# A change to a kernel

A Trainium2 kernel in raw Bass. Each change is traced through the code before it is run; then its result is given, and at the end why.

## The inputs

From the reference program:

~~~python
kernel_name = 'mk_perceiver_d1_seqx_r4_c587e0'
~~~

The reference program's inputs, by name, type and shape:

~~~text
x: float32 [4, 256, 256]
ctx_1024: float32 [4, 4096, 256]
L0_xattn_w_sim: float32 [768]
L0_xattn_b_sim: float32 [1]
L0_xattn_W_qv: float32 [1024, 256]
L0_xattn_b_qv: float32 [256]
L0_attn_Wq: float32 [256, 1024]
L0_attn_Wkv: float32 [256, 2048]
L0_attn_Wo: float32 [1024, 256]
L0_attn_bo: float32 [256]
L0_attn_rel_emb: float32 [32, 16]
L0_ffn_proj_w: float32 [8, 256]
L0_ffn_proj_b: float32 [8]
L0_ffn_expert_bias: float32 [8]
L0_ffn_fc1_w: float32 [8, 512, 256]
L0_ffn_fc1_b: float32 [8, 512]
L0_ffn_fc2_w: float32 [8, 256, 512]
L0_ffn_fc2_b: float32 [8, 256]
L0_ffn_sh1_w: float32 [1024, 256]
L0_ffn_sh1_b: float32 [1024]
L0_ffn_sh2_w: float32 [256, 1024]
L0_ffn_sh2_b: float32 [256]
~~~

## The kernel

This version passes the check below. Parts that the changes do not touch are left out, as marked.

~~~python
from contextlib import ExitStack
import numpy as np
import concourse.bass as bass
from concourse import mybir
F32 = mybir.dt.float32
R32 = mybir.dt.float32r
U32 = mybir.dt.uint32
ALU = mybir.AluOpType
ACT = mybir.ActivationFunctionType
AX = mybir.AxisListType
RMAX = bass.bass_isa.ReduceOp.max
RADD = bass.bass_isa.ReduceOp.add
P = 128
B, N, D = 4, 256, 256
TOK = B * N
TT = TOK // P
# ... lines 17 to 28 left out
BUCKETS, SPAN = 32, 512
E, EH, SH = 8, 512, 1024
CAP = -(-TOK * 2 * 5 // (E * 4))
GW = 2 * N - P
def wait_at(eng, sem, base, per, const, least=0):
    if isinstance(base, int):
        if base * per + const > 0:
            eng.wait_ge(sem, base * per + const)
    else:
        assert least * per + const > 0
        eng.wait_ge(sem, base * per + const)
def carry(eng, passed):
    eng.sem_inc(passed, 1)
class Mem:
    def __init__(self, nc, ctx, stage):
        self.nc, self.ctx, self.stage, self.sems = nc, ctx, stage, []
    def sb(self, name, shape, dt=F32):
        return self.ctx.enter_context(self.nc.sbuf_tensor(f"{self.stage}_{name}", shape, dt))
    def psum(self, name, shape, dt=F32):
        return self.ctx.enter_context(self.nc.psum_tensor(f"{self.stage}_{name}", shape, dt))
    def sem(self, name):
        self.sems.append(self.nc.alloc_semaphore(f"{self.stage}_{name}"))
        return self.sems[-1]
# ... lines 52 to 55 left out
def stage_norm1(nc, g, dram):
    with ExitStack() as ctx:
# ... lines 58 to 66 left out
        oh_in, rel_in, table_done = m.sem("oh_in"), m.sem("rel_in"), m.sem("table_done")
        x_in = [m.sem(f"x_in{i}") for i in range(2)]
        ident_ok, half_ok, stats_ok, mv_ok, var_ok = (m.sem(n) for n in ("ident_ok", "half_ok", "stats_ok", "mv_ok", "var_ok"))
        rstd_ok, e_ok, turned, eT_ok = (m.sem(n) for n in ("rstd_ok", "e_ok", "turned", "eT_ok"))
        with nc.Block() as block:
            @block.sync
            def _(sp):
# ... lines 74 to 86 left out
            def _(pool):
# ... lines 88 to 101 left out
            def _(dve):
# ... lines 103 to 110 left out
                dve.tensor_scalar(var[:, :], mv[:, :, 1], EPS, None, ALU.add).then_inc(var_ok, 1)
                dve.wait_ge(rstd_ok, 1)
                for t in range(TT):
                    dve.tensor_scalar(g.e[:, t, :], g.x[:, t, :], mv[:, t, 0:1], rstd[:, t:t + 1],
                                      ALU.subtract, ALU.mult).then_inc(e_ok, 1)
            @block.tensor
            def _(pe):
# ... lines 118 to 129 left out
            def _(act):
                act.wait_ge(table_done, 1)
                act.mul(g.table[:, :], pB[0:H, :], DH ** 0.5).then_inc(g.table_ok, 1)
# ... lines 133 to 140 left out
def stage_cross(nc, g, dram):
    with ExitStack() as ctx:
# ... lines 143 to 162 left out
        s = {n: m.sem(n) for n in names}
# ... lines 164 to 175 left out
        with nc.Block() as block:
            @block.sync
            def _(sp):
# ... lines 179 to 188 left out
                sp.dma_start(dram["bias_table"].rearrange("q h (r c) -> (q h) r c", c=SPAN),
                             g.table[:, :].unsqueeze(1).broadcast_to([H, P, SPAN])).then_inc(g.table_out, 16)
                sp.wait_ge(g.table_out, 16)
            @block.tensor
            def _(pe):
# ... lines 194 to 233 left out
            def _(act):
# ... lines 235 to 278 left out
            def _(pool):
# ... lines 280 to 302 left out
            def _(dve):
                def make_q(b, nxt):
                    if nxt:
                        wait_at(dve, s["ql_ok"], b, 1, nxt)
                    for kt in range(KT):
                        ins = dve.tensor_scalar(q_raw[:, kt, :], g.eT[:, b + nxt, kt, :], g.wcol[:, kt, 2:3],
                                                g.wcol[:, kt, 1:2], ALU.mult, ALU.add)
# ... lines 310 to 314 left out
                def join(b, part_no):
                    def link(ins, step):
                        ins.then_inc(s["join"], 1)
                        wait_at(dve, s["join"], b, JOIN, step)
                    cols = bass.ds(b * (IT * CS), IT * CS)
                    if part_no == -2:
                        top = g.rowmax[:, bass.ds(b * IT, IT)]
                        mx = maxes[:, cols].rearrange("p (t c) -> p t c", c=CS)
                        link(dve.tensor_reduce(top, mx, AX.X, ALU.max), 1)
                        dve.tensor_tensor(below[:, :, :], mx, top.unsqueeze(2).broadcast_to([P, IT, CS]),
                                          ALU.subtract).then_inc(s["below_ok"], 1)
                    elif part_no == -1:
                        wait_at(dve, s["w8_ok"], b, 1, 1)
                        link(dve.tensor_tensor(wl[:, :, :], w8[:, :, :],
                                               sums[:, cols].rearrange("p (t c) -> p t c", c=CS), ALU.mult), 2)
                        link(dve.tensor_reduce(total[:, :], wl[:, :, :], AX.X, ALU.add), 3)
                        link(dve.reciprocal(rtotal[:, :], total[:, :]), 4)
                        link(dve.tensor_tensor(wn[:, :, :], w8[:, :, :],
                                               rtotal[:, :].unsqueeze(2).broadcast_to([P, IT, CS]), ALU.mult), 5)
                    else:
                        c = part_no
                        for it in range(IT):
                            acc = g.hq[:, b * IT + it, :]
                            if c == 0:
                                ins = dve.tensor_scalar(acc, part[:, it, c, :], wn[:, it, c:c + 1], None, ALU.mult)
                            else:
                                ins = dve.scalar_tensor_tensor(out=acc, in0=part[:, it, c, :], scalar=wn[:, it, c:c + 1],
                                                               in1=acc, op0=ALU.mult, op1=ALU.add)
                        link(ins, 6 + c)
                JOIN = 5 + CS
                def slot(b, k, last_batch):
# ... lines 346 to 359 left out
                    if k >= 2 and k % 2 == 0 and not (last_batch and k - 2 >= SLOTS):
# ... lines 361 to 364 left out
                        dve.reduce_max(maxes[:, bass.ds(col, 1)], pS[:, it, :], AX.X).then_inc(s["maxed"], 1)
                        wait_at(dve, s["maxed"], b, SLOTS // 2, n + 1)
                        dve.tensor_scalar(negmax[:, bass.ds(col, 1)], maxes[:, bass.ds(col, 1)], -1.0, None,
                                          ALU.mult).then_inc(s["neg_ok"], 1)
# ... lines 369 to 380 left out
                for t in range(TT):
                    dve.tensor_tensor_reduce(junk[:, t % 2, :], g.e[:, t, :], g.w1row[:, :], 1.0, 0.0, ALU.mult, ALU.add,
# ... lines 383 to 387 left out
def stage_mix(nc, g, dram):
    with ExitStack() as ctx:
# ... lines 390 to 411 left out
        s = {n: m.sem(n) for n in names}
        with nc.Block() as block:
            @block.sync
            def _(sp):
                sp.dma_start(bq[:, :], dram["b_qv"][None, :].broadcast_to([P, D])).then_inc(s["bq_in"], 16)
            @block.gpsimd
            def _(pool):
# ... lines 419 to 424 left out
                pool.tensor_tensor(g.x[:, :, :], g.x[:, :, :], bq[:, :].unsqueeze(1).broadcast_to([P, TT, D]),
                                   ALU.add).then_inc(s["x_ok"], 1)
# ... lines 427 to 440 left out
            def _(pe):
# ... lines 442 to 493 left out
            def _(act):
# ... lines 495 to 513 left out
            def _(dve):
                steps = [0]
                def link(ins):
                    steps[0] += 1
                    ins.then_inc(s["chain"], 1)
                    dve.wait_ge(s["chain"], steps[0])
                dve.scalar_tensor_tensor(out=rm[:, :], in0=g.rowmax[:, :], scalar=g.bsim[:, 0:1], in1=g.ew1[:, :],
                                         op0=ALU.add, op1=ALU.add).then_inc(s["rm_ok"], 1)
# ... lines 522 to 524 left out
                link(dve.tensor_reduce(bmax[:, :], pairs(rmall), AX.X, ALU.max))
                dve.tensor_tensor(pairs(below), pairs(rm), over(bmax), ALU.subtract).then_inc(s["below_ok"], 1)
                dve.wait_ge(s["wxall_ok"], 1)
                link(dve.tensor_reduce(bsum[:, :], pairs(wxall), AX.X, ALU.add))
                link(dve.reciprocal(brec[:, :], bsum[:, :]))
                dve.tensor_tensor(pairs(wnorm), pairs(wx), over(brec), ALU.mult).then_inc(s["wnorm_ok"], 1)
# ... lines 531 to 533 left out
                def hq_parts(b):
# ... lines 535 to 537 left out
                    dve.tensor_tensor(eh_raw[:, b, :, :], pN[:, b, :, :], g.eT[:, b, :, :], ALU.mult).then_inc(s["eh_raw_ok"], 1)
# ... lines 539 to 542 left out
                def weights(b):
                    for kt in range(KT):
                        ins = dve.scalar_tensor_tensor(out=w14_raw[:, b, kt, :], in0=g.wqv[:, 3 * KT + kt, :],
                                                       scalar=hcT[:, kt, b:b + 1], in1=g.wqv[:, kt, :],
                                                       op0=ALU.mult, op1=ALU.add)
                    ins.then_inc(s["w14_raw_ok"], 1)
                def normalise(b):
                    for it in range(IT):
                        dve.wait_ge(s["mixed"], b * IT + it + 1)
                        tile = g.x[:, b * IT + it, :]
                        dve.tensor_tensor(tile, tile, pX[it][:, 0:D], ALU.add).then_inc(s["x1_ok"], 1)
# ... lines 554 to 561 left out
                    dve.tensor_scalar(var[:, b * IT:(b + 1) * IT], mv[:, b * IT:(b + 1) * IT, 1], EPS, None,
                                      ALU.add).then_inc(s["var_ok"], 1)
                    dve.wait_ge(s["rstd_ok"], b + 1)
                    for t in tiles:
                        dve.tensor_scalar(n2[:, t, :], g.x[:, t, :], mv[:, t, 0:1], rstd[:, t:t + 1],
                                          ALU.subtract, ALU.mult).then_inc(s["n2_ok"], 1)
# ... lines 568 to 592 left out
def stage_values(nc, g, dram):
    with ExitStack() as ctx:
# ... lines 595 to 600 left out
        s = {n: m.sem(n) for n in names}
        wv_in = [m.sem(f"wv_in{i}") for i in range(2)]
        with nc.Block() as block:
            @block.sync
            def _(sp):
# ... lines 606 to 615 left out
            def _(pe):
# ... lines 617 to 627 left out
            def _(act):
# ... lines 629 to 637 left out
            def _(dve):
# ... lines 639 to 648 left out
            def _(pool):
                pool.wait_ge(s["bo_in"], 16)
                pool.tensor_tensor(g.x[:, :, :], g.x[:, :, :], bo[:, :].unsqueeze(1).broadcast_to([P, TT, D]),
                                   ALU.add).then_inc(s["bo_ok"], 1)
        g.used.append(m)
def stage_heads(nc, g, dram):
    with ExitStack() as ctx:
# ... lines 656 to 661 left out
        qk = [[(m.sb(f"{c}h{i}", [P, TOK], R32), m.sb(f"{c}l{i}", [P, TOK], R32)) for c in "qk"] for i in range(2)]
# ... lines 663 to 669 left out
        s = {n: m.sem(n) for n in names}
        bias_in = [m.sem(f"bias_in{i}") for i in range(2)]
# ... lines 672 to 683 left out
        with nc.Block() as block:
            @block.sync
            def _(sp):
# ... lines 687 to 703 left out
            def _(pe):
# ... lines 705 to 749 left out
                for _ in range(2):
                    pe.sem_inc(s["ol_ok"], 1)
# ... lines 752 to 755 left out
            def _(act):
# ... lines 757 to 805 left out
            def _(pool):
# ... lines 807 to 816 left out
                def slot(i, k, last):
                    if k >= 1 and not (last and k - 1 >= UB):
# ... lines 819 to 821 left out
                        for a in range(2 * IT):
                            ins = pool.tensor_scalar(prob[u % 2][:, a, :], prob[u % 2][:, a, :],
                                                     recip[:, u % 2, a:a + 1], 1.0, ALU.mult, ALU.mult)
# ... lines 825 to 834 left out
            def _(dve):
# ... lines 836 to 840 left out
                def slot(i, k, last):
                    if k >= 1 and not (last and (k - 1) // B + 1 >= 2):
                        low_of_qk(i, (k - 1) // B + 1, (k - 1) % B)
                    if not (last and k >= UB):
# ... lines 845 to 850 left out
                        for h in range(2):
                            for it in range(IT):
                                a = h * IT + it
                                ins = dve.tensor_tensor_reduce(
                                    prob[k % 2][:, a, :], pS[:, a, :], bias[par][:, h, P - it * P:P - it * P + N],
                                    -DH ** -0.5, 3.0e38, ALU.add, ALU.min, negmax[:, k % 2, a:a + 1])
# ... lines 857 to 866 left out
                    if k >= 3 and not (last and k - 3 >= UB):
# ... lines 868 to 870 left out
                        for h in range(2):
                            o = [a[h * DH:(h + 1) * DH, i * 2 + pair, b * N:(b + 1) * N] for a in g.oT]
                            ins = dve.tensor_tensor(o[1], pO[u % 2][0:DH, h, :], o[0].bitcast(F32), ALU.subtract)
# ... lines 874 to 878 left out
def stage_out(nc, g, dram):
    with ExitStack() as ctx:
# ... lines 881 to 886 left out
        zeros = m.sb("zeros", [P, CAP * D // P])
# ... lines 888 to 892 left out
        s = {n: m.sem(n) for n in names}
        wo_in = [m.sem(f"wo_in{i}") for i in range(4)]
        PPP = PAIRS // 4
        with nc.Block() as block:
            @block.sync
            def _(sp):
# ... lines 899 to 910 left out
                for e in range(E):
                    sp.dma_start(dram["places"][e, 0:CAP, :].rearrange("c d -> (c d)").rearrange("(p n) -> p n", p=P),
# ... lines 913 to 915 left out
            def _(pool):
# ... lines 917 to 933 left out
            def _(pe):
# ... lines 935 to 956 left out
            def _(act):
# ... lines 958 to 973 left out
            def _(dve):
# ... lines 975 to 982 left out
                def normalise(t):
                    dve.wait_ge(s["rstd_ok"], t + 1)
                    dve.tensor_scalar(g.n3[:, t, :], g.x[:, t, :], mv[:, t, 0:1], rstd[:, t:t + 1],
                                      ALU.subtract, ALU.mult).then_inc(s["n3_ok"], 1)
# ... lines 987 to 991 left out
                for t in range(TT):
                    dve.wait_ge(s["mixed"], t + 1)
                    dve.tensor_tensor(g.x[:, t, :], g.x[:, t, :], pX[t % 3][:, 0:D], ALU.add).then_inc(s["x_ok"], 1)
# ... lines 995 to 999 left out
                    dve.tensor_scalar(var[:, t:t + 1], mv[:, t, 1:2], EPS, None, ALU.add).then_inc(s["var_ok"], 1)
# ... lines 1001 to 1007 left out
def stage_ffn(nc, g, dram):
    with ExitStack() as ctx:
        m = Mem(nc, ctx, "ffn")
        HALVES = 2
        TOKH = TOK // HALVES
        pH = [m.psum(f"pH{i}", [P, 512]) for i in range(2)]
        pR = [m.psum(f"pR{i}", [P, TOK]) for i in range(2)]
        pY = [m.psum(f"pY{i}", [P, 512]) for i in range(2)]
        sh1, sh2 = g.sh1, g.sh2
        zT = g.sh1_raw[0:E, 0, :]
        h_raw = m.sb("h_raw", [P, 4, TOKH])
        h = (g.oT[0][:, :, 0:TOKH], g.oT[0][:, :, TOKH:TOK])
        iota_i, iota_f = m.sb("iota_i", [P, E], mybir.dt.int32), m.sb("iota_f", [P, E])
        earlier = m.sb("earlier", [P, P])
        sig, top8 = m.sb("sig", [P, TT, E]), m.sb("top8", [P, TT, 8])
        pr = m.sb("pr", [P, TT, E])
        col = {n: m.sb(n, [P, TT]) for n in ("smax", "rmax", "psum_", "rsum", "two", "rtwo")}
        idx8 = m.sb("idx8", [P, TT, 8], U32)
        eidx, w2 = m.sb("eidx", [P, TT, 2]), m.sb("w2", [P, TT, 2])
        hot, hotw = m.sb("hot", [P, TT, 2, E]), m.sb("hotw", [P, TT, 2, E])
# ... lines 1028 to 1042 stand in the diff
        rows_of = [min(P, CAP - r * P) for r in range(RT)]
        pXT = pR[0][:, :].rearrange("p (k c) -> p k c", k=KT)
        up_raw = [me.sb(f"up_raw{i}", [P, KT, EH]) for i in range(2)]
        down_raw = [me.sb(f"down_raw{i}", [P, HT, D]) for i in range(2)]
        halves = g.oT[1][:, :, :].rearrange("p a (b c) -> p (a b) c", c=EH)
        up = [[halves[:, KT * (2 * i + j):KT * (2 * i + j + 1), :] for j in range(2)] for i in range(2)]
        quarters = g.oT[1][:, :, :].rearrange("p a (b c) -> p (a b) c", c=D)
        down = [[quarters[:, HT * (4 + 2 * i + j):HT * (5 + 2 * i + j), :] for j in range(2)] for i in range(2)]
        b2 = me.sb("b2", [P, E, D])
        rows = [g.sh2_raw[:, RT * i:RT * (i + 1), :] for i in range(2)]
        xT = [a[:, :, 0:CAP] for a in sh1]
        flat = g.oT[0][:, :, :].rearrange("p a b -> p (a b)")
        eh = [[flat[:, (2 * i + j) * HT * CAP:(2 * i + j + 1) * HT * CAP].rearrange("p (h c) -> p h c", h=HT)
               for j in range(2)] for i in range(2)]
        eh_raw = [a.rearrange("p a b -> p (a b)")[:, 0:HT * CAP].rearrange("p (h c) -> p h c", h=HT)
                  for a in (h_raw[:, :, :], g.n3[:, :, :])]
        y = [junk[i][:, 0:RT * D].rearrange("p (r d) -> p r d", r=RT) for i in range(2)]
        back = [g.sh1_raw[:, :, :].rearrange("p a (b d) -> p (a b) d", d=D), g.sh2_raw[:, :, :]]
        names = ("turned", "xTh_ok", "xTl_ok", "w1h_ok", "w1l_ok", "w2h_ok", "w2l_ok", "h_done", "gelu_ok", "hh_ok",
                 "hl_ok", "y_done", "y_ok", "sum_ok", "result_out")
# ... lines 1063 to 1069 stand in the diff
        def experts(one):
            def run(eng):
                for par in range(2):
                    one(0, par, E)
                with eng.Fori(1, LAST) as i:
                    for par in range(2):
                        one(i, par, E)
                for par in range(2):
                    one(LAST, par, 1 - par)
            return run
        with nc.Block() as block:
            @block.sync
            def _(sp):
                def weights1(e, i):
                    sp.dma_start(up_raw[i][:, :, :], dram["fc1"][e]).then_inc(w1_in[i], 16)
                def weights2(e, i):
                    sp.dma_start(down_raw[i][:, :, :], dram["fc2"][e]).then_inc(w2_in[i], 16)
                def places(e, i):
                    part = dram["places"][e]
                    sp.dma_start(rows[i][:, 0:RT - 1, :],
                                 part[0:(RT - 1) * P, :].rearrange("(r p) d -> p r d", p=P)).then_inc(rows_in[i], 16)
                    sp.dma_start(rows[i][0:rows_of[-1], RT - 1, :], part[(RT - 1) * P:CAP, :]).then_inc(rows_in[i], 16)
                for i in range(2):
                    weights1(i, i)
                    weights2(i, i)
                sp.dma_start(b2[:, :, :], dram["fc2_b"][None, :, :].broadcast_to([P, E, D])).then_inc(b2_in, 16)
                sp.wait_ge(g.scattered, 16 * 2 * TT)
                for i in range(2):
                    places(i, i)
                def store(i, e):
                    at(sp, q["y_ok"], i, 2 * RT, RT * (e + 1))
                    carry(sp, g.sp_passed)
                    out, p = dram["results"][i * 2 + e], e % 2
# ... lines 1103 to 1108 stand in the diff
                        carry(sp, g.sp_passed)
                        weights1(i * 2 + (par + 2), par)
                        at(sp, q["w2l_ok"], i, 2, par + 1)
                        carry(sp, g.sp_passed)
                        weights2(i * 2 + (par + 2), par)
                        at(sp, q["turned"], i, 2, par + 1)
                        carry(sp, g.sp_passed)
                        places(i * 2 + (par + 2), par)
                    if not isinstance(i, int) or i + par > 0:
                        store(i, par - 1)
# ... lines 1119 to 1125 stand in the diff
            def _(pool):
                pool.iota(iota_i[:, :], pattern=[[1, E]], base=0, channel_multiplier=0).then_inc(s["iota_ok"], 1)
                pool.memset(earlier[:, :], 1.0).then_inc(s["tri_ok"], 1)
                pool.wait_ge(s["tri_ok"], 1)
                pool.affine_select(out=earlier[:, :], in_=earlier[:, :], compare_op=ALU.is_gt, fill=0.0, base=0,
                                   pattern=[[-1, P]], channel_multiplier=1).then_inc(s["tri_ok"], 1)
                pool.wait_ge(g.shb2_in, 16)
                pool.tensor_tensor(g.x[:, :, :], g.x[:, :, :], g.shb2[:, :].unsqueeze(1).broadcast_to([P, TT, D]),
                                   ALU.add).then_inc(s["xb_ok"], 1)
                def low_of_h(u):
                    pool.wait_ge(s["hh_ok"], u + 1)
                    pool.tensor_tensor(h[1][:, u % MT, :], h_raw[:, u % 4, :], h[0][:, u % MT, :].bitcast(F32),
                                       ALU.subtract).then_inc(s["hl_ok"], 1)
                def low_of_w(i, e):
                    at(pool, q["w1h_ok"], i, 2, e + 1)
                    p = e % 2
                    pool.tensor_tensor(up[p][1][:, :, :], up_raw[p][:, :, :], up[p][0][:, :, :].bitcast(F32),
                                       ALU.subtract).then_inc(q["w1l_ok"], 1)
# ... lines 1144 to 1158 stand in the diff
                def one(i, par, left):
                    if left > 1:
# ... lines 1161 to 1175 stand in the diff
                    u = half * MT + mt
                    if u >= 2:
                        pe.wait_ge(s["gelu_ok"], u - 1)
                    for kt in range(KT):
                        mm = three_passes(pe, pH[u % 2][:, :], [a[:, kt, mt * P:(mt + 1) * P] for a in sh1],
                                          [a[:, kt, half * TOKH:(half + 1) * TOKH] for a in g.nT], kt == 0, kt == KT - 1)
                    mm.then_inc(s["h_done"], 1)
                def shared(t):
                    if t % 4 == 0:
                        pe.wait_ge(s["hl_ok"], MT if t == 0 else POOL_H)
                        if t:
                            pe.wait_ge(s["hl2_ok"], HALVES * MT - POOL_H)
                    if t >= 2:
                        pe.wait_ge(s["y_ok"], t - 1)
                    for mt in range(MT):
                        mm = three_passes(pe, pY[t % 2][:, 0:D], [a[:, mt, t % 4 * P:(t % 4 + 1) * P] for a in h],
                                          [a[:, mt, :] for a in sh2], mt == 0, mt == MT - 1)
                    mm.then_inc(s["y_done"], 1)
                def pick(u):
                    t, k = u // 2, u % 2
                    if u >= 2:
                        pe.wait_ge(s["ranked"], u - 1)
# ... lines 1198 to 1238 left out
                for mt in range(MT):
# ... lines 1240 to 1244 left out
                def turn(i, e):
                    at(pe, rows_in[e % 2], i, 32, 32 * (e // 2 + 1))
                    at(pe, q["xTl_ok"], i, 2, e)
                    for kt in range(KT):
                        for r in range(RT):
                            n = rows_of[r]
# ... lines 1251 to 1253 left out
                def layer1(i, e):
                    at(pe, q["w1l_ok"], i, 2, e + 1)
                    at(pe, q["xTl_ok"], i, 2, e + 1)
                    for ht in range(HT):
                        at(pe, q["gelu_ok"], i, 2 * HT, e * HT + ht - 1)
                        for kt in range(KT):
                            mm = three_passes(pe, pH[ht % 2][:, 0:CAP], [a[:, kt, ht * P:(ht + 1) * P] for a in up[e % 2]],
                                              [a[:, kt, :] for a in xT], kt == 0, kt == KT - 1)
                        mm.then_inc(q["h_done"], 1)
                def layer2(i, par):
                    at(pe, q["w2l_ok"], i, 2, par + 1)
                    at(pe, q["hl_ok"], i, 2, par + 1)
                    for r in range(RT):
                        n = rows_of[r]
                        c = par * RT + r
                        at(pe, q["y_ok"], i, 2 * RT, max(c - 1, 0))
# ... lines 1270 to 1272 left out
                        mm.then_inc(q["y_done"], 1)
# ... lines 1274 to 1279 left out
                pe.wait_ge(s["ranked"], 2 * TT)
                pe.wait_ge(s["gelu_ok"], HALVES * MT)
                turn(0, 0)
                layer1(0, 0)
                turn(0, 1)
                pe.wait_ge(s["y_ok"], TT)
                experts(one)(pe)
            @block.scalar
            def _(act):
                act.wait_ge(g.gateb_in, 16)
                act.wait_ge(s["gated"], 1)
                act.activation(zT, pR[0][0:E, :], ACT.Identity, bias=g.gate_b[:, 0:1]).then_inc(s["zT_ok"], 1)
                act.wait_ge(g.b1_in, 32)
# ... lines 1293 to 1299 stand in the diff
                    if u >= MT:
                        act.wait_ge(s["y_done"], 4)
                    act.activation(h[0][:, u % MT, :], h_raw[:, u % 4, :], ACT.Copy).then_inc(s["hh_ok"], 1)
                act.wait_ge(s["z_turned"], 1)
                act.activation(sig[:, :, :], pR[1][:, 0:TT * E].rearrange("p (t e) -> p t e", e=E), ACT.Exp,
                               scale=-1.0).then_inc(s["neg_ok"], 1)
                for u in range(4):
                    gelu(u)
                act.wait_ge(s["own_turned"], 1)
                act.wait_ge(s["blank_ok"], 4)
# ... lines 1310 to 1313 left out
                def high_of_w1(i, e):
                    at(act, w1_in[e % 2], i, 16, 16 * (e // 2 + 1))
                    at(act, q["h_done"], i, 2 * HT, HT * (e - 1))
                    act.activation(up[e % 2][0][:, :, :], up_raw[e % 2][:, :, :], ACT.Copy).then_inc(q["w1h_ok"], 1)
                def high_of_w2(i, e):
                    at(act, w2_in[e % 2], i, 16, 16 * (e // 2 + 1))
                    at(act, q["y_done"], i, 2 * RT, RT * (e - 1))
                    act.activation(down[e % 2][0][:, :, :], down_raw[e % 2][:, :, :], ACT.Copy).then_inc(q["w2h_ok"], 1)
                def high_of_x(i, e):
                    at(act, q["turned"], i, 2, e + 1)
                    at(act, q["h_done"], i, 2 * HT, HT * e)
                    act.activation(xT[0][:, :, :], pXT[:, :, 0:CAP], ACT.Copy).then_inc(q["xTh_ok"], 1)
                for u in range(4, HALVES * MT):
                    gelu(u)
                    if u % MT == 5:
                        high_of_w1(0, u // MT)
                    if u % MT == 7:
                        high_of_w2(0, u // MT)
                def gelu_e(i, e):
                    at(act, q["hl_ok"], i, 2, e - 1)
                    for ht in range(HT):
                        at(act, q["h_done"], i, 2 * HT, e * HT + ht + 1)
                        act.activation(eh_raw[e % 2][:, ht, :], pH[ht % 2][:, 0:CAP], ACT.Gelu,
                                       bias=g.b1[:, bass.ds(i * (2 * HT) + (e * HT + ht), 1)]).then_inc(q["gelu_ok"], 1)
                def high_of_h(i, e):
                    at(act, q["gelu_ok"], i, 2 * HT, (e + 1) * HT)
                    at(act, q["y_done"], i, 2 * RT, RT * (e - 1))
                    act.activation(eh[e % 2][0][:, :, :], eh_raw[e % 2][:, :, :], ACT.Copy).then_inc(q["hh_ok"], 1)
# ... lines 1342 to 1357 left out
            def _(dve):
                steps = [0]
                def link(ins):
                    steps[0] += 1
                    ins.then_inc(s["chain"], 1)
                    dve.wait_ge(s["chain"], steps[0])
# ... lines 1364 to 1366 left out
                link(dve.tensor_copy(iota_f[:, :], iota_i[:, :]))
                some = g.ident[:, :].unsqueeze(1).broadcast_to([P, TT, P])
                for table in (ownT[0][:, :], ownT[1][:, :], hotT[:, 0, :], hotT[:, 1, :]):
                    dve.tensor_tensor(table.rearrange("p (t c) -> p t c", c=P), some, some,
                                      ALU.subtract).then_inc(s["blank_ok"], 1)
                dve.wait_ge(s["neg_ok"], 1)
                link(dve.tensor_scalar(sig[:, :, :], sig[:, :, :], 1.0, None, ALU.add))
                link(dve.reciprocal(sig[:, :, :], sig[:, :, :]))
                dve.wait_ge(g.ebias_in, 16)
                link(dve.tensor_tensor(sig[:, :, :], sig[:, :, :], g.ebias[:, :].unsqueeze(1).broadcast_to([P, TT, E]), ALU.add))
                link(dve.tensor_scalar(sig[:, :, :], sig[:, :, :], 1e-12, None, ALU.max))
                link(dve.tensor_reduce(col["smax"][:, :], sig[:, :, :], AX.X, ALU.max))
                link(dve.reciprocal(col["rmax"][:, :], col["smax"][:, :]))
                link(dve.tensor_tensor(pr[:, :, :], sig[:, :, :], wide(col["rmax"][:, :], E), ALU.mult))
                link(dve.tensor_reduce(col["psum_"][:, :], pr[:, :, :], AX.X, ALU.add))
                link(dve.reciprocal(col["rsum"][:, :], col["psum_"][:, :]))
                link(dve.tensor_tensor(pr[:, :, :], pr[:, :, :], wide(col["rsum"][:, :], E), ALU.mult))
                for t in range(TT):
                    ins = dve.max(top8[:, t, :], pr[:, t, :])
                link(ins)
                for t in range(TT):
                    ins = dve.max_index(out=idx8[:, t, :], in_max=top8[:, t, :], in_values=pr[:, t, :])
                link(ins)
                link(dve.tensor_copy(eidx[:, :, :], idx8[:, :, 0:2]))
                link(dve.tensor_tensor(col["two"][:, :], top8[:, :, 0], top8[:, :, 1], ALU.add))
                link(dve.tensor_scalar(col["two"][:, :], col["two"][:, :], 1e-12, None, ALU.max))
                link(dve.reciprocal(col["rtwo"][:, :], col["two"][:, :]))
                link(dve.tensor_tensor(w2[:, :, :], top8[:, :, 0:2], wide(col["rtwo"][:, :], 2), ALU.mult))
                for k in range(2):
                    ins = dve.tensor_tensor(hot[:, :, k, :], iota_f[:, :].unsqueeze(1).broadcast_to([P, TT, E]),
                                            wide(eidx[:, :, k], E), ALU.is_equal)
                link(ins)
                for k in range(2):
                    ins = dve.tensor_tensor(hotw[:, :, k, :], hot[:, :, k, :], wide(w2[:, :, k], E), ALU.mult)
                link(ins)
                link(dve.tensor_tensor(any_[:, :, :], hot[:, :, 0, :], hot[:, :, 1, :], ALU.add))
                link(dve.tensor_tensor(own[:, :, :], hotw[:, :, 0, :], hotw[:, :, 1, :], ALU.add))
                dve.scalar_tensor_tensor(out=own2[:, :, :], in0=any_[:, :, :], scalar=-1.0, in1=own[:, :, :],
                                         op0=ALU.add, op1=ALU.add).then_inc(s["own_ok"], 1)
# ... lines 1406 to 1409 left out
                def rank_pair(u):
                    t, k = u // 2, u % 2
                    dve.wait_ge(s["picked"], u + 1)
                    mine = w2[:, t, k:k + 1]
                    if u >= 2:
                        dve.wait_ge(s["ranked"], u - 1)
                    if t:
                        dve.tensor_scalar(junk[k][:, 0:t * P], pR[u % 2][:, 0:t * P], mine, None, ALU.is_ge, ALU.add,
                                          accum_out=counts[:, t, k, 0:1])
                    dve.tensor_scalar(junk[k][:, t * P:TOK], pR[u % 2][:, t * P:TOK], mine, None, ALU.is_gt, ALU.add,
                                      accum_out=counts[:, t, k, 1:2])
                    dve.scalar_tensor_tensor(out=junk[k][:, TOK:TOK + P], in0=pR[u % 2][:, t * P:(t + 1) * P], scalar=mine,
                                             in1=earlier[:, :], op0=ALU.is_equal, op1=ALU.mult,
                                             accum_out=counts[:, t, k, 2:3]).then_inc(s["ranked"], 1)
                def add_shared(t):
# ... lines 1425 to 1455 stand in the diff
                    at(dve, q["xTh_ok"], i, 2, e + 1)
                    dve.tensor_tensor(xT[1][:, :, :], pXT[:, :, 0:CAP], xT[0][:, :, :].bitcast(F32),
                                      ALU.subtract).then_inc(q["xTl_ok"], 1)
                def low_of_h(i, e):
                    at(dve, q["hh_ok"], i, 2, e + 1)
                    dve.tensor_tensor(eh[e % 2][1][:, :, :], eh_raw[e % 2][:, :, :], eh[e % 2][0][:, :, :].bitcast(F32),
                                      ALU.subtract).then_inc(q["hl_ok"], 1)
                def rows_out(i, par):
                    dve.wait_ge(b2_in, 16)
                    at(dve, y_out[par], i, 32, 0)
                    for r in range(RT):
                        n = rows_of[r]
                        at(dve, q["y_done"], i, 2 * RT, par * RT + r + 1)
                        dve.tensor_tensor(y[par][0:n, r, :], pY[(par * RT + r) % 2][0:n, 0:D], b2[0:n, bass.ds(i * 2 + par, 1), :].rearrange("p a d -> p (a d)"),
                                          ALU.add).then_inc(q["y_ok"], 1)
                def one(i, par, left):
                    if left > 1:
                        low_of_x(i, par + 2)
                    rows_out(i, par)
                    if left > 0:
                        low_of_h(i, par + 1)
                low_of_x(0, 0)
# ... lines 1478 to 1489 stand in the diff
    for stage in g.used:
        nc.clear_and_free_semaphores(stage.sems)
    g.used.clear()
    nc.all_engine_barrier()
def program(nc, dram):
    with ExitStack() as ctx:
        g = Shared()
        m = Mem(nc, ctx, "all")
        g.used = []
        g.x = m.sb("x", [P, TT, D])
        g.ident = m.sb("ident", [P, P])
        g.nT = (m.sb("nTh", [P, KT, TOK], R32), m.sb("nTl", [P, KT, TOK], R32))
        g.sp_passed, g.dve_passed, g.pool_passed = (m.sem(n) for n in ("sp_passed", "dve_passed", "pool_passed"))
        g.table_ok, g.table_out = m.sem("table_ok"), m.sem("table_out")
        mid = ExitStack()
        with mid:
# ... lines 1506 to 1512 left out
            g.wcol_in, g.row_in = c.sem("wcol_in"), c.sem("row_in")
            g.bsim = c.sb("bsim", [P, 1])
            g.rowmax = c.sb("rowmax", [P, TT])
            g.table = c.sb("table", [H, SPAN])
            g.wqv = c.sb("wqv", [P, 4 * KT, D])
            g.wqv_in = c.sem("wqv_in")
            with ExitStack() as sets:
# ... lines 1520 to 1523 left out
                g.T_in = [c.sem(f"T_in{i}") for i in range(2)]
                g.N_in = [c.sem(f"N_in{i}") for i in range(2)]
                g.cTh_ok, g.cTl_ok = c.sem("cTh_ok"), c.sem("cTl_ok")
# ... lines 1527 to 1531 left out
        with ExitStack() as late:
            c = Mem(nc, late, "at")
            g.oT = (c.sb("oTh", [P, PAIRS, TOK], R32), c.sb("oTl", [P, PAIRS, TOK], R32))
            with ExitStack() as vals:
# ... lines 1536 to 1538 left out
                g.x_kept = c.sem("x_kept")
                g.wqk_in = [c.sem(f"wqk_in{i}") for i in range(2)]
                g.v_ok = [c.sem(f"v_ok{i}") for i in range(2)]
# ... lines 1542 to 1544 left out
            with ExitStack() as ffn:
# ... lines 1546 to 1555 left out
                g.scatter, g.gather = c.sb("scatter", [P, TT, 2], U32), c.sb("gather", [P, TT, 2], U32)
                g.share = c.sb("share", [P, TT, 2])
                g.ebias_in, g.sh1_in, g.sh2_in, g.b1_in, g.shb2_in = (
                    c.sem(n) for n in ("ebias_in", "sh1_in", "sh2_in", "b1_in", "shb2_in"))
                g.places_clear, g.gateb_in, g.scattered, g.share_ok = (
                    c.sem(n) for n in ("places_clear", "gateb_in", "scattered", "share_ok"))
                stage_out(nc, g, dram)
                stage_ffn(nc, g, dram)
def bucket_table():
# ... lines 1565 to 1571 left out
    table = np.zeros((BUCKETS, SPAN), np.float32)
    table[bucket, np.arange(2 * N - 1)] = 1
    return table
# ... lines 1575 to 1601 left out
        "fc1": I["L0_ffn_fc1_w"].reshape(E, EH, KT, P).transpose(0, 3, 2, 1),
        "fc2": I["L0_ffn_fc2_w"].reshape(E, D, EH // P, P).transpose(0, 3, 2, 1),
        "fc2_b": I["L0_ffn_fc2_b"],
    }
    return {k: np.ascontiguousarray(v) for k, v in d.items()}
def kernel(**inputs):
    from concourse import bacc
    from concourse.bass_utils import run_bass_kernel_spmd
    arrays = layout({k: np.asarray(v) for k, v in inputs.items()})
    nc = bacc.Bacc("TRN2", target_bir_lowering=False, num_devices=1)
    dram = {k: nc.dram_tensor(k, v.shape, mybir.dt.from_np(v.dtype), kind="ExternalInput").ap() for k, v in arrays.items()}
# ... lines 1613 to 1618 stand in the diff
    r = run_bass_kernel_spmd(nc, [arrays], core_ids=[0])
    return r.results[0]["out"]
~~~

## The check

Each version is built for the chip and then run in the instruction-level simulator with its race detector on. The run must end, and the outputs must be finite and agree with the reference within bounds. A version can fail by a data race, a semaphore race, a deadlock, NaN or inf, wrong values, a read of memory that it has not written, or a refusal by the build. The simulator fills memory that was never written with NaN and refuses most reads of bytes that still belong to an earlier tile. The race detector takes semaphore waits and drains, with what follows from them, as order. Queue order serves between TensorE's matmuls and transposes, except in the row-tile case below; on another engine it does not order a compute instruction's write after an earlier compute instruction's read, whatever the distance. It also counts as data races, when nothing orders them, two engines on one PSUM bank and 32-partition quadrant, reads included; two matmuls from different row tiles of one tiling mode into one bank and quadrant; and two Pool instructions in which different Q7 cores both read or both write the same 16 partitions, the cores being counted from each operand's start partition. A wait on an engine's compute instruction covers its earlier compute instructions. Most reads of SBUF or PSUM bytes last written under another tensor's name are refused, padding included.

## Change 1, to the kernel above

~~~diff
--- before.py
+++ after.py
@@ -1028,15 +1028,17 @@
         any_, own, own2 = m.sb("any", [P, TT, E]), m.sb("own", [P, TT, E]), m.sb("own2", [P, TT, E])
         ownT = (m.sb("ownTh", [P, TOK], R32), m.sb("ownTl", [P, TOK], R32))
         hotT = m.sb("hotT", [P, 2, TOK], R32)
-        counts = m.sb("counts", [P, TT, 2, 3])
-        rank, kept, place, row, placek = (m.sb(n, [P, TT, 2]) for n in ("rank", "kept", "place", "row", "placek"))
+        counts = m.sb("counts", [P, TT, 2, 4])
+        rank, kept, place, row, rowk, share, part2 = (m.sb(n, [P, TT, 2]) for n in
+                                                         ("rank", "kept", "place", "row", "rowk", "share", "part2"))
+        swap, stay = m.sb("swap", [P, TT]), m.sb("stay", [P, TT])
         junk = [m.sb(f"junk{i}", [P, TOK + P]) for i in range(2)]
         names = ("iota_ok", "tri_ok", "gated", "zT_ok", "z_turned", "blank_ok", "chain", "neg_ok", "own_ok", "own_turned", "hot_turned", "ownTh_ok",
                  "ownTl_ok", "hotT_ok", "picked", "ranked", "counts_ok",
-                 "h_done", "gelu_ok", "hh_ok", "hl_ok", "hl2_ok", "y_done", "y_ok", "place_ok", "xb_ok")
+                 "h_done", "gelu_ok", "hh_ok", "hl_ok", "hl2_ok", "y_done", "y_ok", "placed", "place_ok", "xb_ok")
         s = {n: m.sem(n) for n in names}
         MT = SH // P
-        POOL_H = 12
+        POOL_H = 8
         me = Mem(nc, ctx, "exp")
         RT = -(-CAP // P)
         HT = EH // P
@@ -1063,7 +1065,8 @@
         q = {n: me.sem(n) for n in names}
         b2_in = me.sem("b2_in")
         w1_in, w2_in, rows_in, y_out = ([me.sem(f"{n}{i}") for i in range(2)] for n in ("w1_in", "w2_in", "rows_in", "y_out"))
-        back_in = [me.sem(f"back_in{t}") for t in range(TT)]
+        y_early = me.sem("y_early")
+        back_in = [[me.sem(f"back_in{k}_{t}") for t in range(TT)] for k in range(2)]
         LAST = E // 2 - 1
         def at(eng, sem, base, per, const):
             wait_at(eng, sem, base, per, const, least=1)
@@ -1103,6 +1106,11 @@
                     sp.dma_start(out[0:(RT - 1) * P, :].rearrange("(r p) d -> p r d", p=P),
                                  y[p][:, 0:RT - 1, :]).then_inc(y_out[p], 16)
                     sp.dma_start(out[(RT - 1) * P:CAP, :], y[p][0:rows_of[-1], RT - 1, :]).then_inc(y_out[p], 16)
+                    if not (isinstance(i, int) and 2 * i + e == E - 1):
+                        out = dram["early"][i * 2 + e]
+                        sp.dma_start(out[0:(RT - 1) * P, :].rearrange("(r p) d -> p r d", p=P),
+                                     y[p][:, 0:RT - 1, :]).then_inc(y_early, 16)
+                        sp.dma_start(out[(RT - 1) * P:CAP, :], y[p][0:rows_of[-1], RT - 1, :]).then_inc(y_early, 16)
                 def one(i, par, left):
                     if left > 1:
                         at(sp, q["w1l_ok"], i, 2, par + 1)
@@ -1119,7 +1127,7 @@
                 experts(one)(sp)
                 store(LAST, 1)
                 for t in range(TT):
-                    sp.wait_ge(q["sum_ok"], 2 * (t + 1))
+                    sp.wait_ge(q["sum_ok"], TT + t + 1)
                     sp.dma_start(dram["out"].rearrange("b (t p) d -> (b t) p d", p=P)[t], g.x[:, t, :]).then_inc(q["result_out"], 16)
                 sp.wait_ge(q["result_out"], 16 * TT)
             @block.gpsimd
@@ -1144,15 +1152,13 @@
                     at(pool, q["w2h_ok"], i, 2, e + 1)
                     pool.tensor_tensor(down[p][1][:, :, :], down_raw[p][:, :, :], down[p][0][:, :, :].bitcast(F32),
                                        ALU.subtract).then_inc(q["w2l_ok"], 1)
-                for u in range(MT):
+                for u in range(POOL_H):
                     low_of_h(u)
                 low_of_w(0, 0)
-                for u in range(MT, POOL_H):
-                    low_of_h(u)
-                pool.wait_ge(s["place_ok"], 1)
                 pool.wait_ge(g.places_clear, 16 * E)
                 every_place = dram["places"].rearrange("e c d -> (e c) d")
                 for t in range(TT):
+                    pool.wait_ge(s["place_ok"], t + 1)
                     for k in range(2):
                         pool.indirect_dma_start(every_place, bass.IndirectOffsetOnAxis(ap=g.scatter[:, t, k:k + 1], axis=0),
                                                 g.n3[:, t, :], None).then_inc(g.scattered, 16)
@@ -1161,15 +1167,16 @@
                         low_of_w(i, par + 2)
                 low_of_w(0, 1)
                 experts(one)(pool)
-                for i in range(2):
-                    pool.wait_ge(y_out[i], 32 * (E // 2))
-                pool.wait_ge(g.share_ok, 2)
-                table = dram["results"].rearrange("e c d -> (e c) d")
-                for t in range(TT):
-                    for k in range(2):
+                pool.wait_ge(g.share_ok, 4)
+                for k, name in ((0, "early"), (1, "results")):
+                    pool.wait_ge(y_early if k == 0 else y_out[0], 32 * ((E - 1) if k == 0 else E // 2))
+                    if k == 1:
+                        pool.wait_ge(y_out[1], 32 * (E // 2))
+                    table = dram[name].rearrange("e c d -> (e c) d")
+                    for t in range(TT):
                         pool.indirect_dma_start(back[k][:, t, :], None, table,
                                                 bass.IndirectOffsetOnAxis(ap=g.gather[:, t, k:k + 1], axis=0)
-                                                ).then_inc(back_in[t], 16)
+                                                ).then_inc(back_in[k][t], 16)
             @block.tensor
             def _(pe):
                 def hidden(half, mt):
@@ -1293,7 +1300,7 @@
                 def gelu(u):
                     act.wait_ge(s["h_done"], u + 1)
                     if u >= 4:
-                        act.wait_ge(s["hl_ok"], u - 3)
+                        act.wait_ge(*((s["hl_ok"], u - 3) if u - 3 <= POOL_H else (s["hl2_ok"], u - 3 - POOL_H)))
                     act.activation(h_raw[:, u % 4, :], pH[u % 2][:, :], ACT.Gelu,
                                    bias=g.shb1[:, u % MT:u % MT + 1]).then_inc(s["gelu_ok"], 1)
                     act.wait_ge(s["gelu_ok"], u + 1)
@@ -1425,31 +1432,47 @@
                     dve.wait_ge(s["y_done"], t + 1)
                     dve.tensor_tensor(g.x[:, t, :], g.x[:, t, :], pY[t % 2][:, 0:D], ALU.add).then_inc(s["y_ok"], 1)
                 dve.memset(counts[:, 0, :, 0], 0.0).then_inc(s["counts_ok"], 1)
+                dve.tensor_scalar(counts[:, :, :, 3], eidx[:, :, :], float(TOK), None, ALU.mult).then_inc(s["counts_ok"], 1)
+                def places_of(t):
+                    dve.wait_ge(s["counts_ok"], 2)
+                    dve.wait_ge(s["ranked"], 2 * t + 2)
+                    dve.tensor_reduce(place[:, t, :], counts[:, t, :, :], AX.X, ALU.add).then_inc(s["placed"], 1)
+                    dve.wait_ge(s["placed"], t + 1)
+                    dve.tensor_copy(g.scatter[:, t, :], place[:, t, :]).then_inc(s["place_ok"], 1)
+                def rank_next(u):
+                    rank_pair(u)
+                    if u % 2 == 0 and u:
+                        places_of(u // 2 - 1)
                 for u in range(5):
-                    rank_pair(u)
+                    rank_next(u)
                 dve.wait_ge(s["xb_ok"], 1)
                 for t in range(4):
                     add_shared(t)
-                    rank_pair(5 + 2 * t)
-                    rank_pair(6 + 2 * t)
+                    rank_next(5 + 2 * t)
+                    rank_next(6 + 2 * t)
                 for u in range(13, 2 * TT):
-                    rank_pair(u)
-                dve.wait_ge(s["counts_ok"], 1)
-                dve.wait_ge(s["ranked"], 2 * TT)
-                link(dve.tensor_reduce(rank[:, :, :], counts[:, :, :, :], AX.X, ALU.add))
-                link(dve.tensor_scalar(kept[:, :, :], rank[:, :, :], float(CAP), None, ALU.is_lt))
-                link(dve.scalar_tensor_tensor(out=place[:, :, :], in0=eidx[:, :, :], scalar=float(TOK), in1=rank[:, :, :],
-                                              op0=ALU.mult, op1=ALU.add))
-                dve.tensor_copy(g.scatter[:, :, :], place[:, :, :]).then_inc(s["place_ok"], 1)
-                link(dve.scalar_tensor_tensor(out=row[:, :, :], in0=eidx[:, :, :], scalar=float(CAP), in1=rank[:, :, :],
-                                              op0=ALU.mult, op1=ALU.add))
-                link(dve.tensor_tensor(placek[:, :, :], row[:, :, :], kept[:, :, :], ALU.mult))
-                dve.tensor_tensor(g.share[:, :, :], w2[:, :, :], kept[:, :, :], ALU.mult).then_inc(g.share_ok, 1)
-                dve.tensor_copy(g.gather[:, :, :], placek[:, :, :]).then_inc(g.share_ok, 1)
+                    rank_next(u)
+                places_of(TT - 1)
                 for u in range(POOL_H, HALVES * MT):
                     dve.wait_ge(s["hh_ok"], u + 1)
                     dve.tensor_tensor(h[1][:, u % MT, :], h_raw[:, u % 4, :], h[0][:, u % MT, :].bitcast(F32),
                                       ALU.subtract).then_inc(s["hl2_ok"], 1)
+                link(dve.tensor_reduce(rank[:, :, :], counts[:, :, :, 0:3], AX.X, ALU.add))
+                link(dve.tensor_scalar(kept[:, :, :], rank[:, :, :], float(CAP), None, ALU.is_lt))
+                link(dve.scalar_tensor_tensor(out=row[:, :, :], in0=eidx[:, :, :], scalar=float(CAP), in1=rank[:, :, :],
+                                              op0=ALU.mult, op1=ALU.add))
+                link(dve.tensor_tensor(rowk[:, :, :], row[:, :, :], kept[:, :, :], ALU.mult))
+                link(dve.tensor_tensor(share[:, :, :], w2[:, :, :], kept[:, :, :], ALU.mult))
+                link(dve.tensor_tensor(swap[:, :], rowk[:, :, 0], rowk[:, :, 1], ALU.is_gt))
+                link(dve.tensor_scalar(stay[:, :], swap[:, :], -1.0, 1.0, ALU.mult, ALU.add))
+                link(dve.tensor_tensor(row[:, :, 0], rowk[:, :, 0], rowk[:, :, 1], ALU.min))
+                link(dve.tensor_tensor(row[:, :, 1], rowk[:, :, 0], rowk[:, :, 1], ALU.max))
+                dve.tensor_copy(g.gather[:, :, :], row[:, :, :]).then_inc(g.share_ok, 2)
+                for k in range(2):
+                    link(dve.tensor_tensor(part2[:, :, 0], share[:, :, k], stay[:, :], ALU.mult))
+                    link(dve.tensor_tensor(part2[:, :, 1], share[:, :, 1 - k], swap[:, :], ALU.mult))
+                    link(dve.tensor_tensor(g.share[:, :, k], part2[:, :, 0], part2[:, :, 1], ALU.add))
+                    dve.sem_inc(g.share_ok, 1)
                 for t in range(4, TT):
                     add_shared(t)
                 def low_of_x(i, e):
@@ -1478,12 +1501,13 @@
                 low_of_x(0, 1)
                 low_of_h(0, 0)
                 experts(one)(dve)
-                for t in range(TT):
-                    dve.wait_ge(back_in[t], 32)
-                    for k in range(2):
+                for k in range(2):
+                    for t in range(TT):
+                        dve.wait_ge(back_in[k][t], 16)
+                        if k:
+                            dve.wait_ge(q["sum_ok"], t + 1)
                         dve.scalar_tensor_tensor(out=g.x[:, t, :], in0=back[k][:, t, :], scalar=g.share[:, t, k:k + 1],
                                                  in1=g.x[:, t, :], op0=ALU.mult, op1=ALU.add).then_inc(q["sum_ok"], 1)
-                        dve.wait_ge(q["sum_ok"], 2 * t + k + 1)
 class Shared:
     pass
 def give_back(nc, g):
@@ -1613,6 +1637,7 @@
     dram["bias_table"] = nc.dram_tensor("bias_table", (PAIRS, 2, P * SPAN), F32, kind="Internal").ap()
     dram["x_kept"] = nc.dram_tensor("x_kept", (P, TT, D), F32, kind="Internal").ap()
     dram["places"] = nc.dram_tensor("places", (E, TOK, D), F32, kind="Internal").ap()
+    dram["early"] = nc.dram_tensor("early", (E - 1, CAP, D), F32, kind="Internal").ap()
     dram["results"] = nc.dram_tensor("results", (E, CAP, D), F32, kind="Internal").ap()
     dram["out"] = nc.dram_tensor("out", (B, N, D), F32, kind="ExternalOutput").ap()
     program(nc, dram)
~~~

### Trace

1. Inventory, in diff order.
 - Tiles: `counts` grows to 4 columns. `placek` goes. `rowk`, `share`, `part2`, `swap`, `stay` arrive. `placed` is a new semaphore. `POOL_H` goes 12 to 8.
 - `y_early` is new, and `back_in` becomes 2 x TT semaphores.
 - SP `store`: two extra DMAs per expert from `y[p]` to `early`, except for expert 7. The output wait becomes `TT + t + 1`.
 - Pool: 8 low parts, a per-tile `place_ok` wait, and the gather split by k over `early` and `results`.
 - ACT: `gelu` waits on `hl_ok` or `hl2_ok`.
 - DVE: `places_of`, `rank_next`, the moved `hl2` loop, sorting of rows and shares, and the final sum ordered k outer.
 - DRAM: `early` is (7, CAP, D).

2. Sizes. TOK = 1024, TT = 8, CAP = ceil(10240/32) = 320, RT = 3, `rows_of` = 128, 128, 64. The new SBUF tiles add a few hundred bytes per partition, so the growth is small.

3. Is `counts` complete when `places_of(t)` reads it? `rank_next(2)` issues pair 2, then `places_of(0)` waits `ranked` >= 2, which covers pairs 0 and 1 and their accumulator outputs. `places_of(3)` runs after pair 8 and waits for 8. `places_of(7)` comes after the loop and waits for 16. Column 0 of t = 0 comes from the memset and column 3 from `tensor_scalar(... eidx ... float(TOK))`; both are covered by `counts_ok` >= 2. The sum is expert*1024 + rank, exact in fp32 below 8192. `placed` >= t+1 precedes the copy. Closed.

4. Does Pool see a finished scatter column? `place_ok` rises by one per tile copy and Pool waits t+1 before its two scatters. Each offset lies within 8*1024 rows. Closed.

5. Can the minimum row leave `early`? `rowk` = (expert*320 + rank)*kept, and the two experts of a token differ. The smaller kept row belongs to expert 6 at most, so it is below 7*320 = 2240. A dropped choice gives row 0 with share 0. For swap = 1, `g.share[...,0]` = share1 and `[...,1]` = share0. For equal zeros, stay = 1 and each share goes with row 0. The values are right.

6. Is that chain ordered on VectorE? Each producer goes through `link` except the gather copy, which only reads `row`, and `row` is not written again. `part2` is rewritten for k = 1 only after the linked add has read it. `share_ok` reaches 2 + 1 + 1 = 4. A `sem_inc` is a sequencer instruction and can fire before earlier engine work completes, but the link before it has waited for the share write, and the 4 also needs the copy's 2. Closed.

7. The `h_raw` ring. `gelu(11)` waits `hl_ok` >= 8, which Pool reaches. `gelu(12)` overwrites slot 0, used by u = 8, and waits `hl2_ok` >= 1, which DVE gives for u = 8. `gelu(15)` waits `hl2_ok` >= 4, which is u = 11. Slot protection is correct. `h[1]` slot 0 is rewritten after `hh_ok` >= 9, which lies behind ACT's `y_done` >= 4, so shared tiles 0 to 3 have been read.

8. Can that wait close a cycle? `hl2_ok` now comes after all 16 ranks, which need `picked` up to 16. `hidden` for u = 14 waits `gelu_ok` >= 13, hence `gelu(12)`. Should PE issue u = 14 ahead of its last picks, it would stop. The order of picks and hidden units stands in the lines left out (1198 to 1244), so this stays an unproven risk.

9. `y_early` counts. Stores cover experts 0 to 7: `one(0,1)` stores 0, the loop stores 2i-1 and 2i, `one(3,0)` stores 5, `one(3,1)` stores 6, and the tail stores 7. Only the tail meets `2 * i + e == E - 1`. Seven stores of 32 make 224, equal to Pool's wait of 32*7. Pool therefore reads a fully landed `early`.

10. Gather destinations. `back[0]` is `g.sh1_raw`, while `rows` lie in `g.sh2_raw`. The k = 0 gather can overlap expert 7 without touching the row buffers. `back[1]` is filled only after both `y_out` reach 128. Closed.

11. The source of the early stores is `y[p]`. Who protects `y[p]` until they have read it? DVE rewrites it in `rows_out`, whose only guard on stores is `at(dve, y_out[par], i, 32, 0)`. With i = 1, par = 0, DVE waits `y_out[0]` >= 32. Those 32 come from expert 0's two DMAs into `results`. The two DMAs into `early` read the same `y[0]` but raise `y_early`, and they are issued after the `results` pair. DVE then writes `y[0][0:n, r, :]` for expert 2.

12. Does something else order them? Another wait in `rows_out` is `y_done`, from PE layer2, which follows weights and `hl_ok` and does not itself wait on `y_early`. SP does not wait on `y_early` in `store`, and issuing a later DMA does not show that an earlier one has finished. The Trainium skill's DMA page says that completion is not FIFO per issuing engine and that only a DMA's own full semaphore count shows it done. The only wait on `y_early` is Pool's at 224, after the experts. In the middle trip i = 2, par = 1, `y_out[1]` >= 64 likewise leaves expert 3's early reads open against expert 5's writes. In the last trip, i = 3, par = 0, expert 4's reads are open against expert 6's writes. Expert 7's write of `y[1]` meets expert 5's early reads in the same way.

13. Final sum. k = 0 raises `sum_ok` to 8. For k = 1, tile t waits t+1, which covers the first addition to that tile. SP stores tile t at 9 + t. The `back_in[k][t]` semaphores hold 16 each for one gather. Closed.

14. Weighing. Routing, bounds, counts and sums hold. The possible cycle of step 8 depends on unprinted lines. Steps 11 and 12 give a write to `y` after a DMA read with no ordering wait, from expert 2 onward, and this holds on every schedule. The forecast is a data race between the early-store DMAs and VectorE.

Verdict before the run: it fails with a data race (chance of passing: 5 in 100).

### Result

The version failed with a data race.

~~~text
RaceCondition: Single-core race (core 0)
WRITE(ffn_junk0) without proper synchronization with prior op READ(ffn_junk0) that updates exp_y_early to 144, but this WRITE only waited on exp_y_early >= 128. The prior op is SDMA packets on HWDGE queue of SP (qSPDynamicHW) engines 0,1,2,3,4,5,6,7,8,9,10,11,12,13,14,15 (#134 on engine 0).
Prior Instruction I-5109 :  SP DMACopy out=[dt.float32@early_set:R[SP_tmp_5101][[256, 128], [32768, 2], [1, 256]], R64[SP_bcreg1_lo:SP_bcreg1_hi]] in=[dt.float32@ffn_junk0_set:[[1152, 128], [256, 2], [1, 256]], R64[SP_bcreg1_lo:SP_bcreg1_hi]] queue=qSPDynamicHW mode=Copy oob_is_err=True cce_op=AluOpType.bypass single_packet=False ant_dge_precooked=True  update:S[exp_y_early]+=16
Current Instruction I-6925 : DVE TensorTensor wait:S[exp_y_done]>=19 out=[dt.float32@ffn_junk0_set:[[1152, 128], [1, 256]]] in=[dt.float32@ffn_pY0_set:[[512, 128], [1, 256]], dt.float32@exp_b2_set+1536:[[2048, 128], [1, 256]]] op=AluOpType.add  update:S[exp_y_ok]++1
~~~

## Trying a fix

Step 12 found this fault. `exp_y_early` 144 marks expert 4's first early store; `exp_y_done` >= 19 and `b2` offset 1536 mark expert 6's write of `ffn_junk0`, that is `y[0]`. A repair must include the early reads in both buffers' reuse waits; `y_out[p]` already serves there.

~~~diff
--- before.py
+++ after.py
@@ -1066,5 +1066,4 @@
         b2_in = me.sem("b2_in")
         w1_in, w2_in, rows_in, y_out = ([me.sem(f"{n}{i}") for i in range(2)] for n in ("w1_in", "w2_in", "rows_in", "y_out"))
-        y_early = me.sem("y_early")
         back_in = [[me.sem(f"back_in{k}_{t}") for t in range(TT)] for k in range(2)]
         LAST = E // 2 - 1
@@ -1110,6 +1109,6 @@
                         out = dram["early"][i * 2 + e]
                         sp.dma_start(out[0:(RT - 1) * P, :].rearrange("(r p) d -> p r d", p=P),
-                                     y[p][:, 0:RT - 1, :]).then_inc(y_early, 16)
-                        sp.dma_start(out[(RT - 1) * P:CAP, :], y[p][0:rows_of[-1], RT - 1, :]).then_inc(y_early, 16)
+                                     y[p][:, 0:RT - 1, :]).then_inc(y_out[p], 16)
+                        sp.dma_start(out[(RT - 1) * P:CAP, :], y[p][0:rows_of[-1], RT - 1, :]).then_inc(y_out[p], 16)
                 def one(i, par, left):
                     if left > 1:
@@ -1170,7 +1169,7 @@
                 pool.wait_ge(g.share_ok, 4)
                 for k, name in ((0, "early"), (1, "results")):
-                    pool.wait_ge(y_early if k == 0 else y_out[0], 32 * ((E - 1) if k == 0 else E // 2))
-                    if k == 1:
-                        pool.wait_ge(y_out[1], 32 * (E // 2))
+                    if k == 0:
+                        pool.wait_ge(y_out[0], 64 * (E // 2))
+                    pool.wait_ge(y_out[1], 64 * (E // 2 - 1) + 32 * k)
                     table = dram[name].rearrange("e c d -> (e c) d")
                     for t in range(TT):
@@ -1486,5 +1485,5 @@
                 def rows_out(i, par):
                     dve.wait_ge(b2_in, 16)
-                    at(dve, y_out[par], i, 32, 0)
+                    at(dve, y_out[par], i, 64, 0)
                     for r in range(RT):
                         n = rows_of[r]
~~~

VectorE now waits for 64 per earlier expert in a buffer, so all four store DMAs have finished before reuse. Pool waits for 256 and 192 before the first gather, then 224 on `y_out[1]`; expert 7's stores follow VectorE's wait for 192, so their increments are ordered. No wait looks ahead of its stores, so no cycle is expected. The remaining risk is a fault in the final gathers or sum that the race hid. Chance of passing: 87 in 100.

The patched version passed the check.

The run confirms that no race, deadlock or wrong value is left in the simulator; the patched version was not run on a chip. The patch cures the fault: `y_out[par]` now counts both store pairs before `y[par]` is rewritten. It gives up the separate count of early stores, while the first gather still does not wait for expert 7's stores. Both parities are mended, and the printed lines show no other place.

## Why change 1 failed

The deciding rule is from the DMA page of the Trainium skill: a DMA is known to be done once its full semaphore count has arrived, and the count of an earlier DMA says nothing about a later one. Before the change, `y_out` counted every store from `y[p]`, so `at(dve, y_out[par], i, 32, 0)` was enough. The change's early stores read the same `y[p]` but raise `y_early`, on which VectorE never waits. A chip could be harmed too, since no wait stops expert 6's sums from entering expert 4's `early` rows (not run).

The trace in hindsight. The forecast was right. Step 11 decided it, by asking who holds `y[p]` for the second store, and step 12 named the very pair, expert 4's early reads and expert 6's write.

Step 12 is too wide in saying that only a DMA's own full count shows it done. Within one ring a later packet's write comes after an earlier packet's read, so a wait on a later load that uses every ring of an earlier store can show that the store has read its source. The message credits VectorE with `y_early` >= 128 although VectorE has no wait on it.

Step 14's "from expert 2 onward", and step 12's pair of expert 3's early reads and expert 5's writes, are likely false under that order. For experts 2 to 5, VectorE's `one` first runs `low_of_x(i, par + 2)`, which waits through `xTh_ok` and `turned` for a `places` load that SP issues after the early pair in question. At i = 3 that call is skipped, and the message names expert 6's write, the first one without it.

Step 8 rested on left-out lines. The patched version leaves that order alone and passes, so its cycle does not arise in the simulator.

To carry over. When a change adds a second DMA that reads a reused buffer and raises a new semaphore, check that the rewrite is ordered after that DMA's read, by a wait on the new semaphore or by a wait on something that is itself ordered after the read. The older store's count does not cover a DMA issued after it.
